# A change to a kernel

A Trainium2 kernel in Tile. Each change is traced through the code before it is run; then its result is given, and at the end why.

## The inputs

From the reference program:

~~~python
kernel_name = 'mk_decoder_postln_d2_seqx_r4_4b9cbd'
~~~

The reference program's inputs, by name, type and shape:

~~~text
x: float32 [8, 256, 256]
ctx_768: float32 [8, 77, 192]
L0_attn_Wq: float32 [256, 256]
L0_attn_Wk: float32 [256, 256]
L0_attn_Wv: float32 [256, 512]
L0_attn_Wg: float32 [256, 512]
L0_attn_gk_w1: float32 [256, 16]
L0_attn_gk_w2: float32 [16, 256]
L0_attn_gk_b2: float32 [256]
L0_attn_g_norm_w: float32 [128]
L0_attn_Wo: float32 [512, 256]
L0_xattn_Wq: float32 [256, 256]
L0_xattn_bq: float32 [256]
L0_xattn_Wkv: float32 [512, 192]
L0_xattn_bkv: float32 [512]
L0_xattn_Wo: float32 [256, 256]
L0_xattn_bo: float32 [256]
L0_ffn_Wg: float32 [256, 8]
L0_ffn_W1: float32 [8, 256, 512]
L0_ffn_W2: float32 [8, 256, 512]
L0_ffn_W3: float32 [8, 512, 256]
L1_attn_Wq: float32 [256, 256]
L1_attn_bq: float32 [256]
L1_attn_Wk: float32 [256, 256]
L1_attn_bk: float32 [256]
L1_attn_Wv: float32 [256, 256]
L1_attn_bv: float32 [256]
L1_attn_Wo: float32 [256, 256]
L1_attn_bo: float32 [256]
L1_xattn_Wq: float32 [256, 256]
L1_xattn_bq: float32 [256]
L1_xattn_Wk: float32 [192, 256]
L1_xattn_bk: float32 [256]
L1_xattn_Wv: float32 [192, 256]
L1_xattn_bv: float32 [256]
L1_xattn_Wo: float32 [256, 256]
L1_xattn_bo: float32 [256]
L1_ffn_gate_w: float32 [8, 256]
L1_ffn_w1: float32 [8, 256, 256]
L1_ffn_b1: float32 [8, 256]
L1_ffn_w2: float32 [8, 256, 256]
L1_ffn_b2: float32 [8, 256]
~~~

## The kernel

This version passes the check below. Parts that the changes do not touch are left out, as marked.

~~~python
from contextlib import ExitStack
import numpy as np
import concourse.bass as bass
import concourse.tile as tile
from concourse import mybir
from concourse._compat import with_exitstack
from concourse.masks import make_identity
F32 = mybir.dt.float32
BF16 = mybir.dt.bfloat16
I32 = mybir.dt.int32
AF = mybir.ActivationFunctionType
ALU = mybir.AluOpType
AX = mybir.AxisListType
PSUM = bass.MemoryType.PSUM
P = 128
B, S, D = 8, 256, 256
NT = B * S
NC = NT // P
NG = NT // 512
KV, DC = 77, 192
H, DH = 16, 16
GH, DV = 4, 128
NE = 8
FF = 512
CAP = int(1.25 * NT / NE)
NB0 = 2 * NT // P + NE - 1
NBS = 2 * NT // P + NE // 2
NS = -(-CAP // P)
NB1 = NE * NS
EPS = 1e-5
BIG = 1e30
LEAST = 1.8048514e-35
WIDTHS = (1, 2, 4, 8, 16, 32, 64, 128)
ORDERED = {mybir.EngineType.PE, mybir.EngineType.Activation, mybir.EngineType.DVE, mybir.EngineType.Pool}
NEAR = 6
@with_exitstack
def decoder_kernel(ctx: ExitStack, tc: tile.TileContext, a, out):
    nc = tc.nc
    cpool = ctx.enter_context(tc.tile_pool(name="const", bufs=1))
    small = ctx.enter_context(tc.tile_pool(name="small", bufs=4))
    ps = ctx.enter_context(tc.tile_pool(name="ps", bufs=8, space=PSUM))
    dram = ctx.enter_context(tc.tile_pool(name="dram", bufs=1, space=bass.MemoryType.DRAM))
    def mm(dst, pairs):
        n = len(pairs)
        for i, (l, r) in enumerate(pairs):
            nc.tensor.matmul(dst, l, r, start=(i == 0), stop=(i == n - 1))
    def load(pool, name, src, shape, pattern=None, eng=None, **kw):
        t = pool.tile(shape, F32, tag=name, name=name)
        (eng or nc.sync).dma_start(out=t, in_=src.rearrange(pattern, **kw) if pattern else src)
        return t
    def load_k(pool, name, src, n, eng=None):
        return load(pool, name, src, [P, src.shape[0] // P, n], "(c p) n -> p c n", p=P, eng=eng)
    def load_192(pool, name, src, n, eng=None):
        t = pool.tile([P, 2, n], F32, tag=name, name=name)
        (eng or nc.sync).dma_start(out=t[:, 0, :], in_=src[0:P, :])
        (eng or nc.sync).dma_start(out=t[0:DC - P, 1, :], in_=src[P:DC, :])
        return t
    def load_row(pool, name, src):
        n = src.shape[0]
        t = pool.tile([P, n], F32, tag=name, name=name)
        nc.gpsimd.dma_start(out=t, in_=src.partition_broadcast(P))
        return t
    def load_col(pool, name, src, eng=None):
        return load(pool, name, src, [P, src.shape[0] // P], "(c p) -> p c", eng, p=P)
    ident = cpool.tile([P, P], F32, tag="ident", name="ident")
    make_identity(nc, ident)
    mhalf = cpool.tile([P, GH], F32, tag="mhalf", name="mhalf")
    nc.gpsimd.memset(mhalf, -0.5)
    ones = cpool.tile([P, P], F32, tag="ones", name="ones")
    nc.gpsimd.memset(ones, 1.0)
    x = cpool.tile([P, NC, D], F32, tag="x", name="x")
    xT = cpool.tile([P, 2, NT], F32, tag="xT", name="xT")
    def load_batch(b):
        nc.sync.dma_start(
            out=x[:, 2 * b:2 * b + 2, :],
            in_=a["x"][S * b:S * (b + 1), :].rearrange("(c p) d -> p c d", p=P),
        )
    load_batch(0)
    def xt(dc, c):
        return xT[:, dc, c * P:(c + 1) * P]
    aw = ctx.enter_context(tc.tile_pool(name="attn_w", bufs=1, reuse_waits="tile"))
    waiting = {}
    def moments(b, y):
        st = small.tile([P, 2, 6], F32, tag="st2", name="st2")
        mv = small.tile([P, 2, 2], F32, tag="mv2", name="mv2")
        rs = small.tile([P, 2], F32, tag="rs2", name="rs2")
        nm = small.tile([P, 2], F32, tag="nm2", name="nm2")
        for c in range(2):
            nc.vector.bn_stats(st[:, c, :], y[:, c, :])
        for c in range(2):
            nc.vector.bn_aggr(mv[:, c, :], st[:, c, :])
        nc.gpsimd.tensor_scalar(rs, mv[:, :, 1], EPS, None, ALU.add)
        nc.gpsimd.tensor_tensor(rs, rs, mhalf[:, 0:2], ALU.pow)
        nc.gpsimd.tensor_scalar(nm, mv[:, :, 0], -1.0, None, ALU.mult)
        nc.gpsimd.tensor_tensor(nm, nm, rs, ALU.mult)
        waiting[b] = y, rs, nm
    def norm(b):
        y, rs, nm = waiting.pop(b)
        for c in range(2):
            nc.scalar.activation(
                x[:, 2 * b + c, :], y[:, c, :], AF.Identity, bias=nm[:, c:c + 1], scale=rs[:, c:c + 1]
            )
    def add_residual(b, p, res, wk):
        y = wk.tile([P, 2, D], F32, tag="y2", name="y2")
        nc.vector.tensor_tensor(y, p, res, ALU.add)
        moments(b, y)
    def keep_rate(n):
        p = ps.tile([P, 512], F32, tag="ps", name="p_none")
        for i in range(n):
            nc.tensor.matmul(p[:, 0:P], ident, ident, start=True, stop=True)
    def turn_batch(b):
        pt = ps.tile([P, 2, 2, P], F32, tag="ps", name="pt_x")
        for c in range(2):
            for dc in range(2):
                nc.tensor.transpose(pt[:, dc, c, :], x[:, 2 * b + c, dc * P:(dc + 1) * P], ident)
        nc.scalar.copy(
            xT[:, :, S * b:S * (b + 1)], pt.rearrange("p k c t -> p k (c t)")
        )
    def round_of(steps, b):
        return [
            (lambda f=f, n=b + ahead, args=args: f(n, *args))
            for f, ahead, *args in steps if 0 <= b + ahead < B
        ]
    def run(calls):
        with tc.manual_schedule(engines=ORDERED):
            for f in calls:
                f()
    def alternate(first, second):
        n, m = len(first), len(second)
        r = [((k + 1) / n, 0, f) for k, f in enumerate(first)] + [((k + 1) / m, 1, f) for k, f in enumerate(second)]
        return [f for _, _, f in sorted(r, key=lambda e: e[:2])]
    def gla(late_loads):
        back = ExitStack()
        bw = back.enter_context(tc.tile_pool(name="gla_bw", bufs=1, side="right", reuse_waits="tile"))
        bk = back.enter_context(tc.tile_pool(name="gla_bk", bufs=2, side="right", reuse_waits="tile"))
        front = ExitStack()
        wp = front.enter_context(tc.tile_pool(name="gla_w", bufs=1, reuse_waits="tile"))
        gp = front.enter_context(tc.tile_pool(name="gla_g", bufs=2, reuse_waits="tile"))
        wk = front.enter_context(tc.tile_pool(name="gla_wk", bufs=2, reuse_waits="tile"))
        w1 = wp.tile([P, 2, 32], F32, tag="w1", name="w1")
        w2 = wp.tile([64, 256], F32, tag="w2", name="w2")
        one = wp.tile([64, 1], F32, tag="one", name="one")
        nc.vector.memset(w1, 0.0)
        nc.vector.memset(w2, 0.0)
        nc.vector.memset(one, 0.0)
        nc.sync.dma_start(
            out=w1[:, :, 0:16], in_=a["L0_attn_gk_w1"].rearrange("(c p) n -> p c n", p=P)
        )
        wq = load_k(wp, "wq", a["L0_attn_Wq"], 256)
        nc.gpsimd.dma_start(out=one[16:17, :], in_=a["c_iota"][0:1, 1:2])
        for i in range(2):
            nc.gpsimd.dma_start(out=w2[32 * i:32 * i + 16, :], in_=a["L0_attn_gk_w2"])
        nc.gpsimd.dma_start(out=w2[16:17, :], in_=a["L0_attn_gk_b2"].unsqueeze(0))
        wkk = load_k(wp, "wkk", a["L0_attn_Wk"], 256)
        gw = load_col(bw, "gw", a["L0_attn_g_norm_w"])
        load_batch(1)
        wv = load_k(wp, "wv", a["L0_attn_Wv"], 512)
        wg = load_k(wp, "wg", a["L0_attn_Wg"], 512)
        near_mask = load(wp, "near", a["c_near"], [P, NEAR, 32], "p (l t) -> p l t", l=NEAR)
        load_batch(2)
        wo = load_k(bw, "wo", a["L0_attn_Wo"], 256)
# ... lines 162 to 164 left out
        def kept(pool, shape, tag, value, n=2):
            r = []
            for i in range(n):
                t = pool.tile(shape, F32, tag=f"{tag}{i}", name=f"{tag}{i}")
                (nc.gpsimd if len(made) % 2 else nc.vector).memset(t, value)
                made.append(t)
                r.append(t)
            return r
        made = []
        halves = {w: kept(wp, [P, S // w, 4], f"halves{w}", 1.0) for w in WIDTHS[:-1]}
        qls, kls, rts, ez = {}, {}, {}, {}
        aTs = kept(bw, [P, 2, 2, P], "aT", 0.0, 4)
        qT, kT, v, gate, bT, po_, on, near_ = {}, {}, {}, {}, {}, {}, {}, {}
        def turn_in(b):
            pt = ps.tile([P, 2, 2, P], F32, tag="ps", name="pt_in")
            for c in range(2):
                for dc in range(2):
                    nc.tensor.transpose(pt[:, dc, c, :], x[:, 2 * b + c, dc * P:(dc + 1) * P], ident)
            nc.scalar.copy(xT[:, :, S * b:S * (b + 1)], pt.rearrange("p k c t -> p k (c t)"))
        def queries_keys(b):
            for name, w, d in (("q", wq, qT), ("k", wkk, kT)):
                d[b] = gp.tile([P, 2, S], F32, tag=name, name=name + "T")
                p = ps.tile([P, 2, S], F32, tag="ps", name="p_" + name)
                for j in range(2):
                    mm(p[:, j, :], [
                        (w[:, dc, j * P:(j + 1) * P], xT[:, dc, S * b:S * (b + 1)]) for dc in range(2)
                    ])
                nc.scalar.activation(
                    d[b].rearrange("p j t -> p (j t)"), p.rearrange("p j t -> p (j t)"),
                    AF.Copy, scale=0.125 if name == "q" else 1.0,
                )
        def low_rank(b):
            p = ps.tile([P, 2, S], F32, tag="ps", name="p_r")
            for dc in range(2):
                mm(p[32 * dc:32 * dc + 32, 0, :], [(w1[:, dc, :], xT[:, dc, S * b:S * (b + 1)])])
            rts[b] = wk.tile([64, S], F32, tag="rt", name="rt")
            nc.scalar.activation(rts[b], p[0:64, 0, :], AF.Identity, bias=one[:, 0:1])
        def decays(b):
            rt = rts.pop(b)
            z = ps.tile([P, 2, S], F32, tag="ps", name="p_z")
            for j in range(2):
                mm(z[:, j, :], [(w2[:, j * P:(j + 1) * P], rt)])
            e = wk.tile([P, 2, S], F32, tag="e", name="e", bufs=1)
            flat = [t.rearrange("p j t -> p (j t)") for t in (e, z)]
            nc.scalar.activation(flat[0], flat[1], AF.Abs)
            nc.scalar.activation(flat[0], flat[0], AF.Exp, scale=-1.0)
            nc.scalar.activation(flat[0], flat[0], AF.Ln, bias=ones[:, 0:1])
            ez[b] = e, z
        def two(b, l):
            return halves[WIDTHS[l]][b % 2][:, :, 1:3]
        def logarithm(b):
            e, z = ez[b]
            nc.vector.scalar_tensor_tensor(e, z, 0.0, e, ALU.min, ALU.subtract)
        def decay(b):
            e, _ = ez.pop(b)
            nc.scalar.activation(
                two(b, 0), e.rearrange("p j t -> p (j t)").rearrange("p (n h) -> p n h", h=2), AF.Exp, scale=1.0 / 16.0
            )
            qls[0, b], kls[1, b] = qT[b], kT[b]
        def levels(b, first, end):
            for l, w in enumerate(WIDTHS[first:end], first):
# ... lines 226 to 230 left out
                for n, d, side in (("q", qls, 1), ("k", kls, 0)):
# ... lines 232 to 235 left out
                    t = d[w, b] = gp.tile([P, 2, P if last else S], F32, tag=f"{n}l{w}", name=f"{n}l{w}")
# ... lines 237 to 248 left out
        def values(b, c):
            if b == B:
                return [lambda: None] * 3
            if c == 0:
                v[b] = bk.tile([P, 2, 512], F32, tag="v", name="v")
            p = ps.tile([P, 512], F32, tag="ps", name="p_v")
            return [
                lambda dc=dc: nc.tensor.matmul(
                    p, xt(dc, 2 * b + c), wv[:, dc, :], start=(dc == 0), stop=(dc == 1)
                ) for dc in range(2)
            ] + [lambda: nc.scalar.copy(v[b][:, c, :], p)]
        def first_values(b, c):
            if b == 0:
                for f in values(b, c):
                    f()
        def gates(b, c):
            if c == 0:
                gate[b] = bk.tile([P, 2, 512], F32, tag="gate", name="gate")
            p = ps.tile([P, 512], F32, tag="ps", name="p_g")
            mm(p, [(xt(dc, 2 * b + c), wg[:, dc, :]) for dc in range(2)])
            nc.scalar.activation(gate[b][:, c, :], p, AF.Silu)
        def near(b, c):
            p = near_[b, c] = [ps.tile([P, 2, NEAR, 32], F32, tag="ps", name="p_near") for _ in range(2)]
# ... lines 272 to 274 left out
            for l in range(NEAR):
# ... lines 276 to 280 left out
                for j in range(2):
                    for i in range(4):
                        ts = slice(c * P + 32 * i, c * P + 32 * i + 32)
                        for h in range(2):
                            r = slice(64 * h, 64 * h + 64)
                            mm(p[h][32 * i:32 * i + 32, j, l, :], [(k[r, j, ts], q[r, j, ts])])
            copy()
        def near_sums(b, c):
            p = near_.pop((b, c))
            m = wk.tile([P, 2, 2, NEAR, 32], F32, tag="m", name="m")
# ... lines 291 to 294 left out
            s = wk.tile([P, 2, 2, 32], F32, tag="s", name="s")
# ... lines 296 to 298 left out
            for i in range(4):
                r = slice(32 * i, 32 * i + 32)
                (nc.gpsimd.tensor_copy if i % 2 else nc.vector.tensor_copy)(aT[r, :, :, r], s[r])
        def far(b, c):
            p = [ps.tile([P, 2, 2, P], F32, tag="ps", name="p_far") for _ in range(2)]
            o = c * P
            for w, s0, s1, t0, t1 in ((64, 0, 64, 64, 128), (32, 0, 64, 32, 64), (32, 64, 128, 96, 128)):
                for j in range(2):
                    for h in range(2):
                        r = slice(64 * h, 64 * h + 64)
                        mm(p[h][s0:s1, 0, j, t0:t1], [
                            (kls[w, b][r, j, o + s0:o + s1], qls[w, b][r, j, o + t0:o + t1])
                        ])
            if c:
                for j in range(2):
                    for h in range(2):
                        r = slice(64 * h, 64 * h + 64)
                        mm(p[h][:, 1, j, :], [(kls[P, b][r, j, :], qls[P, b][r, j, :])])
            aT = aTs[2 * (b % 2) + c]
            for h in range(2):
# ... lines 319 to 321 left out
            if c:
                bT[b] = bk.tile([P, 2, 2, P], F32, tag="bT", name="bT")
                for h in range(2):
                    nc.scalar.copy(bT[b][:, h], p[h][:, 1])
        def outputs(b, c):
            aT = aTs[2 * (b % 2) + c]
            po = ps.tile([P, GH, DV], F32, tag="ps", name="p_o")
            for h in range(GH):
                hv = slice(h * DV, (h + 1) * DV)
                pairs = [(aT[:, h % 2, h // 2, :], v[b][:, c, hv])]
                if c:
                    pairs.append((bT[b][:, h % 2, h // 2, :], v[b][:, 0, hv]))
                mm(po[:, h, :], pairs)
            sq = bk.tile([P, DV], F32, tag="sq", name="sq")
            ss = small.tile([P, GH], F32, tag="ss", name="ss")
            for h in range(GH):
                nc.scalar.activation(sq, po[:, h, :], AF.Square, accum_out=ss[:, h:h + 1])
            nc.gpsimd.tensor_scalar(ss, ss, 1.0 / DV, EPS, ALU.mult, ALU.add)
            nc.gpsimd.tensor_tensor(ss, ss, mhalf, ALU.pow)
            po_[b, c] = po, ss
        def gated(b, c):
            po, ss = po_.pop((b, c))
            on[b, c] = bk.tile([P, GH, DV], F32, tag="on", name="on")
            for h in range(GH):
                nc.vector.scalar_tensor_tensor(
                    on[b, c][:, h, :], po[:, h, :], ss[:, h:h + 1],
                    gate[b][:, c, h * DV:(h + 1) * DV], ALU.mult, ALU.mult,
                )
        def turn(b, c):
            o = on.pop((b, c))
            pt = ps.tile([P, GH, P], F32, tag="ps", name="pt_o")
            for h in range(GH):
                nc.tensor.transpose(pt[:, h, :], o[:, h, :], ident)
            on[b, c, "T"] = oT = bk.tile([P, GH, P], F32, tag="oT", name="oT")
            nc.scalar.copy(oT.rearrange("p h t -> p (h t)"), pt.rearrange("p h t -> p (h t)"))
        def project(b):
            py = ps.tile([P, 2, D], F32, tag="ps", name="p_y")
            for c in range(2):
                oT = on.pop((b, c, "T"))
                mm(py[:, c, :], [(oT[:, h, :], wo[:, h, :]) for h in range(GH)])
            add_residual(b, py, x[:, 2 * b:2 * b + 2, :], bk)
        def project_now(b):
            if b != B - 2:
                project(b)
# ... lines 366 to 394 left out
        def first():
            p = ps.tile([P, 512], F32, tag="ps", name="p_first")
            for i in range(4):
                nc.tensor.transpose(p[:, i * P:(i + 1) * P], ident, ident)
            t = small.tile([P, 1], F32, tag="first", name="first")
            nc.scalar.copy(t, p[:, 0:1])
        run([first])
        for b in range(-2, B - 1):
            run(round_of(steps, b))
            if b == -1:
                nc.gpsimd.tensor_scalar(wo, wo, gw[:, 0:1], None, ALU.mult)
        last = round_of(steps, B - 1)
        n = 9
# ... lines 408 to 410 left out
    def max_buffers(pool):
        r = []
        for i in range(2):
            m = pool.tile([P, 2, 4, 32], BF16, tag=f"mx{i}", name=f"mx{i}", bufs=1)
            nc.gpsimd.memset(m, 0.0)
            r.append(m)
        return r
    class Steps:
        def __init__(self, w, mxs, wk, bk, clamp=None):
            self.wq, self.bq, _, _, _, _, self.wo, self.bo = w
            self.mxs, self.wk, self.bk, self.clamp = mxs, wk, bk, clamp
            self.qT, self.m, self.mT, self.u, self.o, self.y, self.py = {}, {}, {}, {}, {}, {}, {}
        def less(self, b):
            if b not in self.m:
                self.m[b] = self.wk.tile([P, 2, 4, 4], F32, tag="m", name="m")
            return self.m[b]
        def queries(self, b, t):
            if t == 0:
                self.qT[b] = self.wk.tile([P, 2, S], F32, tag="qT", name="qT", bufs=3)
            p = ps.tile([P, S], F32, tag="ps", name="p_q")
            mm(p, [(self.wq[:, dc, t * P:(t + 1) * P], xT[:, dc, S * b:S * (b + 1)]) for dc in range(2)])
            nc.scalar.activation(self.qT[b][:, t, :], p, AF.Identity, bias=self.bq[:, t:t + 1], scale=0.25)
        def parts(self, b):
            m, mx = self.m.pop(b), self.mxs[b % 2]
            if self.clamp is not None:
                nc.vector.tensor_scalar(m, m, -self.clamp, self.clamp - 80.0, ALU.max, ALU.min)
            nc.vector.tensor_copy(mx[:, :, :, 0:4], m)
            nc.vector.tensor_tensor(m, m, mx[:, :, :, 0:4], ALU.subtract)
            nc.vector.tensor_copy(mx[:, :, :, 4:8], m)
            nc.vector.tensor_tensor(mx[:, :, :, 8:12], m, mx[:, :, :, 4:8], ALU.subtract)
        def less_max(self, b):
            mx = self.mxs[b % 2]
            p = ps.tile([P, 2, P], BF16, tag="ps", name="p_mx")
            for c in range(2):
                nc.tensor.transpose(p[:, c, :], mx[:, c].rearrange("p j d -> p (j d)"), identb)
            self.mT[b] = self.wk.tile([P, S], BF16, tag="mT", name="mT")
            nc.scalar.copy(self.mT[b], p.rearrange("p c q -> p (c q)"))
        def shift(self, b, tiles, t, n):
            for a_ in range(2):
                for j in range(4):
                    r = slice(32 * j, 32 * j + 32)
                    nc.tensor.matmul(
                        tiles[j][0:n, a_, :], chosen[r, 2 * t + a_, 0:n], self.mT[b][r, :],
                        start=False, stop=(a_ == 1), skip_group_check=True,
                    )
        def keep(self, b, h, pv):
            if h == 0:
                self.u[b] = self.bk.tile([P, 4, S], F32, tag="u", name="u")
            nc.scalar.copy(
                self.u[b][:, 2 * h:2 * h + 2, :].rearrange("p t q -> p (t q)"),
                pv.rearrange("p t q -> p (t q)"),
            )
        def divide(self, b):
            u = self.u.pop(b)
            o = self.o[b] = self.bk.tile([P, 2, H, DH], F32, tag="o", name="o")
            for c in range(2):
                pt = ps.tile([P, H, 32], F32, tag="ps", name="pt_u")
# ... lines 468 to 472 left out
                rc = small.tile([P, H], F32, tag="rc", name="rc")
# ... lines 474 to 477 left out
        def residual(self, b):
            if self.bo is None:
                self.y[b] = x[:, 2 * b:2 * b + 2, :]
                return
            xb = self.y[b] = self.bk.tile([P, 2, D], F32, tag="xb", name="xb")
            nc.gpsimd.tensor_tensor(
                xb, x[:, 2 * b:2 * b + 2, :], self.bo.unsqueeze(1).broadcast_to([P, 2, D]), ALU.add
            )
        def turn(self, b):
            o = self.o[b]
            pt = ps.tile([P, 2, 2, P], F32, tag="ps", name="pt_o")
            for c in range(2):
                for dc in range(2):
                    nc.tensor.transpose(
                        pt[:, c, dc, :], o[:, c, 8 * dc:8 * dc + 8, :].rearrange("p h d -> p (h d)"), ident
                    )
            oT = self.o[b] = self.bk.tile([P, 2, 2, P], F32, tag="oT", name="oT")
            nc.scalar.copy(oT.rearrange("p c k t -> p (c k t)"), pt.rearrange("p c k t -> p (c k t)"))
        def project(self, b):
            oT = self.o.pop(b)
            py = self.py[b] = ps.tile([P, 2, D], F32, tag="ps", name="p_y")
            for c in range(2):
                mm(py[:, c, :], [(oT[:, c, dc, :], self.wo[:, dc, :]) for dc in range(2)])
        def settle(self, b):
            add_residual(b, self.py.pop(b), self.y.pop(b), self.bk)
    def xcontext(w, ctxT, es):
        wkk, bk, wv, bv = w[2:6]
        kvp = es.enter_context(tc.tile_pool(name="x_kv", bufs=1, reuse_waits="tile"))
        keys = kvp.tile([P, 2, B, 2, KV], F32, tag="keys", name="keys")
        vals = kvp.tile([P, B, H, 32], F32, tag="vals", name="vals")
        nc.gpsimd.memset(vals[:, :, :, DH:32], 1.0)
        def key_part(t, four):
            p = ps.tile([P, 4, KV], F32, tag="ps", name="p_k")
# ... lines 511 to 522 left out
        def value_part(b):
            p = ps.tile([P, D], F32, tag="ps", name="p_v")
            s = slice(b * KV, (b + 1) * KV)
            mm(p[0:KV, :], [(ctxT[:, 0, s], wv[:, 0, :]), (ctxT[0:64, 1, s], wv[0:64, 1, :])])
            nc.vector.tensor_tensor(
                vals[0:KV, b, :, 0:DH],
                p[0:KV, :].rearrange("p (h d) -> p h d", h=H),
                bv[0:KV, :].rearrange("p (h d) -> p h d", h=H), ALU.add,
            )
        def context(b, part):
            if part == 2:
                value_part(b)
            elif b in (0, 2):
                key_part(part, b // 2)
        return context, keys, vals
    def xattn(w, given, clamp, route, es):
        context, keys, vals = given
        wk = es.enter_context(tc.tile_pool(name="x_wk", bufs=2, reuse_waits="tile"))
        st = Steps(w, max_buffers(wk), wk, wk, clamp)
        def maxima(b, c):
            tiles = [ps.tile([P, 4, KV], F32, tag="ps", name="p_s") for _ in range(4)]
            for t in range(2):
                for j in range(4):
                    r = slice(32 * j, 32 * j + 32)
                    mm(tiles[j][:, 2 * t:2 * t + 2, :].rearrange("p a m -> p (a m)"), [(
                        st.qT[b][r, t, c * P:(c + 1) * P],
                        keys[r, t, b, :, :].rearrange("p a m -> p (a m)"),
                    )])
            for j, p in enumerate(tiles):
                nc.vector.tensor_reduce(st.less(b)[:, c, j, :], p, AX.X, ALU.max, negate=True)
        weights = {}
        def weigh(b, t):
            tiles = [ps.tile([P, 2, S], F32, tag="ps", name="p_st") for _ in range(4)]
# ... lines 556 to 563 left out
            e = weights[b, t] = wk.tile([P, 4, 2, S], F32, tag="e", name="e", bufs=2)
# ... lines 565 to 568 left out
        def clip(b, t):
            e = weights[b, t][0:KV]
            nc.vector.tensor_scalar(e, e, LEAST, 1.0, ALU.max, ALU.min)
        def average(b, h):
            pv = ps.tile([P, 2, S], F32, tag="ps", name="p_pv")
            for i in range(2):
                for j in range(4):
                    mm(
                        pv[32 * j:32 * j + 32, i, :],
                        [(vals[0:KV, b, 8 * h + 4 * i + j, :], weights[b, h][0:KV, j, i, :])],
                    )
            st.keep(b, h, pv)
# ... lines 581 to 617 left out
        (store, _), (logits, _), (rank, _) = route(0, 2)[0], route(1, 2)[1], route(2, 2)[1]
# ... lines 619 to 662 left out
    def self_attn(w, masks, bring, add, bias, es, fs):
        wkk, bk, wv, bv = w[2:6]
        tk = es.enter_context(tc.tile_pool(name="s_tk", bufs=2, side="right", reuse_waits="tile"))
        kvp = fs.enter_context(tc.tile_pool(name="s_kv", bufs=1, side="right", reuse_waits="tile"))
        wk = fs.enter_context(tc.tile_pool(name="s_wk", bufs=2, side="right", reuse_waits="tile"))
        st = Steps(w, max_buffers(kvp), wk, tk)
        vals = []
        for i in range(2):
            v = kvp.tile([P, 2, H, 32], F32, tag=f"vals{i}", name=f"vals{i}")
# ... lines 672 to 674 left out
        def keys(b, h):
            if h == 0:
                kTs[b] = wk.tile([P, 2, 2, S], F32, tag="kT", name="kT")
            p = ps.tile([P, S], F32, tag="ps", name="p_k")
            mm(p, [(wkk[:, dc, h * P:(h + 1) * P], xT[:, dc, S * b:S * (b + 1)]) for dc in range(2)])
            for i in range(2):
                nc.scalar.activation(
                    kTs[b][:, h, i, :], p, AF.Identity,
                    bias=bk[:, 2 * i + h:2 * i + h + 1], scale=half[:, i:i + 1],
                )
        def values(b):
            p = ps.tile([P, 2, D], F32, tag="ps", name="p_v")
            for c in range(2):
                mm(p[:, c, :], [(xt(dc, 2 * b + c), wv[:, dc, :]) for dc in range(2)])
            for c in range(2):
                nc.vector.tensor_tensor(
                    vals[b % 2][:, c, :, 0:DH],
                    p[:, c, :].rearrange("p (h d) -> p h d", h=H),
                    bv.rearrange("p (h d) -> p h d", h=H), ALU.add,
                )
        def masked(c, name):
            tiles = [ps.tile([P, 2, S], F32, tag="ps", name=name) for _ in range(4)]
            o = slice((1 - c) * P, (2 - c) * P)
            for j in range(4):
                nc.tensor.matmul(
                    tiles[j][:, :, o], identb, masks[:, c, :].unsqueeze(1).broadcast_to([P, 2, P]),
                    start=True, stop=False, skip_group_check=True,
                )
            return tiles
# ... lines 704 to 716 left out
        def weigh(b, t, c):
            tiles = [ps.tile([P, 2, S], F32, tag="ps", name="p_st") for _ in range(4)]
# ... lines 719 to 727 left out
            for i, p in enumerate(tiles):
                e = wk.tile([P, 2, S], F32, tag="e", name="e", bufs=18)
# ... lines 730 to 737 left out
        def biased(b):
            xb = x[:, 2 * b:2 * b + 2, :]
            nc.gpsimd.tensor_tensor(xb, xb, bias.unsqueeze(1).broadcast_to([P, 2, D]), ALU.add)
        def average(b, h):
            pv = ps.tile([P, 2, S], F32, tag="ps", name="p_pv")
            for i in range(2):
                for j in range(4):
                    mm(pv[32 * j:32 * j + 32, i, :], [
                        (vals[b % 2][:, c, 8 * h + 4 * i + j, :], weights[b, h, j, c][:, i, :])
                        for c in range(2)
                    ])
            st.keep(b, h, pv)
# ... lines 750 to 780 left out
    class Route:
        def __init__(self, layer, wg, pool, work):
            self.layer, self.wg, self.pool, self.work = layer, wg, pool, work
            self.rows = dram.tile([NC, 1 if layer else 2, P, D], F32, tag="rows", name="rows")
# ... lines 785 to 800 left out
        def kept(self, shape, tag, dtype=F32):
            return self.pool.tile([P, *shape], dtype, tag=tag, name=tag)
        def temp(self, shape, tag, dtype=F32, **kw):
            return self.work.tile([P, *shape], dtype, tag=tag, name=tag, **kw)
        def chunks(self, b):
            if b < B - 2:
                return slice(2 * b - 2, 2 * b + 2) if b % 2 else None
            return slice(2 * b, 2 * b + 2)
        def store(self, b):
            for k in range(1 if self.layer else 2):
                nc.sync.dma_start(
                    out=self.rows[2 * b:2 * b + 2, k].rearrange("c p d -> p c d"), in_=x[:, 2 * b:2 * b + 2, :]
                )
        def logits(self, b):
# ... lines 815 to 818 left out
            p = ps.tile([P, 512], F32, tag="ps", name="p_l")
# ... lines 820 to 857 left out
        def count(self, b):
# ... lines 859 to 862 left out
            p = self.p[b] = ps.tile([P, 512], F32, tag="ps", name="p_rank")
# ... lines 864 to 914 left out
        def enter(self, b):
# ... lines 916 to 919 left out
            p = ps.tile([P, 512], F32, tag="ps", name="p_tok")
# ... lines 921 to 928 left out
        def choose(self):
            p = ps.tile([P, 512], F32, tag="ps", name="p_cnt")
# ... lines 931 to 944 left out
        def slots(self):
# ... lines 946 to 952 left out
            p = ps.tile([P, 512], F32, tag="ps", name="p_rank")
# ... lines 954 to 974 left out
            p = ps.tile([P, 512], F32, tag="ps", name="p_tok")
# ... lines 976 to 994 left out
            def places():
                nc.vector.tensor_scalar(none, at, 0.0, 4.0 * NT, ALU.is_lt, ALU.mult)
                nc.vector.tensor_tensor(to, at, none, ALU.add)
            return tok, to, places
        def weigh(self):
# ... lines 1000 to 1004 left out
            pt = ps.tile([P, 512], F32, tag="ps", name="pt_w")
# ... lines 1006 to 1008 left out
            wrows = dram.tile([NT, 1], F32, tag="wrows", name="wrows")
            nc.sync.dma_start(out=wrows.rearrange("(c p) o -> c (p o)", p=P), in_=wT[0:NC, :])
            return wrows
        def plain(self, b):
            moments(b, x[:, 2 * b:2 * b + 2, :])
        def give(self, b):
            y, rs, nm = waiting.pop(b)
            o = self.temp([2, D], "plain", bufs=2)
            for c in range(2):
                nc.scalar.activation(o[:, c, :], y[:, c, :], AF.Identity, bias=nm[:, c:c + 1], scale=rs[:, c:c + 1])
            self.given.append(nc.sync.dma_start(
                out=out[S * b:S * (b + 1), :].rearrange("(c p) d -> p c d", p=P), in_=o
            ))
    def routing(route):
        def steps(i, late):
            return [
                [(lambda b: route().store(b), -late), (lambda b: route().enter(b), -late - 2)],
                [(lambda b: route().count(b), -late - 1), (lambda b: route().logits(b), -late)],
                [(lambda b: route().place(b), -late - 1), (lambda b: route().rank(b), -late)],
                [lambda b: route().plain(b), lambda b: route().give(b)],
            ][i]
        return steps
    def turns(cs):
        return iota[:, 1:1 + 2 * NC].rearrange("p (c k) -> p k c", k=2)[:, :, cs]
    def gather(out, table, index):
        nc.gpsimd.indirect_dma_start(
            out=out, out_offset=None, in_=table,
            in_offset=bass.IndirectOffsetOnAxis(ap=index, axis=0),
        )
    def scatter(table, index, rows, sent):
        s = nc.gpsimd.indirect_dma_start(
            out=table, out_offset=bass.IndirectOffsetOnAxis(ap=index, axis=0), in_=rows, in_offset=None,
        )
        for other in sent:
            tc.declare_no_dep(s.ins, other.ins, reason="no two slots go to one place")
        sent.append(s)
    def load_back(z, rows, sent):
        s = nc.sync.dma_start(out=z, in_=rows)
        for other in sent:
            tc.add_manual_dep(
                s.ins, other.ins.name,
                mybir.DependencyInfo(mybir.DependencyClass.Sync, mybir.DependencyReason.DATA),
                reason="any block may have written these rows",
            )
    def returned(ys, n):
        return ys[0:2 * NT, :].rearrange("(b c k p) d -> b p (c k) d", c=n, k=2, p=P)
    def combine(ys, sent, wgt, wk):
        zs = {}
        def bring(b):
            zs[b] = wk.tile([P, 4, D], F32, tag="z", name="z", bufs=3)
            load_back(zs[b], returned(ys, 2)[b], sent)
        def add(b):
            z = zs.pop(b)
            y = wk.tile([P, 2, D], F32, tag="yc", name="yc")
            for c in range(2):
                n = 2 * b + c
                for k in range(2):
                    nc.vector.scalar_tensor_tensor(
                        y[:, c, :], z[:, 2 * c + k, :], wgt[:, k, n:n + 1], y[:, c, :] if k else x[:, n, :],
                        ALU.mult, ALU.add,
                    )
            moments(b, y)
        return bring, add
    def ffn0(r, w1, w2, w3, ys, dump, meanwhile):
        rows = r.rows.rearrange("c k p d -> (c k p) d")
        with ExitStack() as es:
            es.enter_context(tc.manual_schedule(engines=ORDERED - {mybir.EngineType.Pool}))
            gp = es.enter_context(tc.tile_pool(name="f_g", bufs=1, reuse_waits="tile"))
            entry = ExitStack()
            ep = entry.enter_context(tc.tile_pool(name="f_e", bufs=1, reuse_waits="tile"))
            p = ps.tile([P, 512], F32, tag="ps", name="p_cnt")
            mm(p[:, 0:NE], [(onesb, r.acc[:, NC, :])])
            over = ep.tile([P, NE, NC], F32, tag="over", name="over")
            nb = gp.tile([P, NE], F32, tag="nb", name="nb")
# ... lines 1083 to 1087 left out
            before = ep.tile([P, NE, NE], F32, tag="before", name="before")
            base = gp.tile([P, NE], F32, tag="base", name="base")
            nc.vector.tensor_tensor(before, tri, nb.unsqueeze(1).broadcast_to([P, NE, NE]), ALU.mult)
            nc.vector.tensor_reduce(base, before, AX.X, ALU.add)
            t = ep.tile([P, 2, NC, NE], F32, tag="t", name="t")
            q = gp.tile([P, 2, NC], F32, tag="q", name="q")
# ... lines 1094 to 1099 left out
            pt = ps.tile([P, 512], F32, tag="ps", name="p_tok")
            for k in range(2):
                ob = ep.tile([P, NC, NB0], BF16, tag="ob", name="ob")
                o2 = ep.tile([P, NC, 2, NB0], BF16, tag=f"o2{k}", name="o2")
# ... lines 1104 to 1117 left out
            tf = gp.tile([P, NB0], F32, tag="tf", name="tf")
            tok = gp.tile([P, NB0], I32, tag="tok", name="tok")
            dst = gp.tile([P, NB0], I32, tag="dst", name="dst")
            none = gp.tile([P, NB0], F32, tag="none", name="none")
# ... lines 1122 to 1125 left out
            past = ep.tile([P, NB0, NE], F32, tag="past", name="past")
            be = gp.tile([P, NB0], F32, tag="be", name="be")
            bi = gp.tile([P, NB0], I32, tag="bei", name="bei")
# ... lines 1129 to 1134 left out
            used = gp.tile([P, 1], I32, tag="used", name="used")
# ... lines 1136 to 1138 left out
            wk = es.enter_context(tc.tile_pool(name="f_wk", bufs=3, reuse_waits="tile"))
            def returns():
                nc.vector.scalar_tensor_tensor(none, tf, 0.0, dump, ALU.is_lt, ALU.mult)
                nc.vector.tensor_tensor(dst, tf, none, ALU.add)
                d = gp.tile([P, NC, NE], F32, tag="d", name="d")
                nc.vector.tensor_tensor(d, r.m[:, 0], r.m[:, 1], ALU.subtract)
                nc.vector.tensor_tensor(d, d, r.lg, ALU.mult)
                nc.vector.tensor_reduce(q[:, 0], d, AX.X, ALU.add)
                nc.scalar.activation(wgt[:, 0], q[:, 0], AF.Sigmoid)
                nc.scalar.activation(wgt[:, 1], q[:, 0], AF.Sigmoid, scale=-1.0)
            raw, xgs, ws, hTs, sent = {}, {}, {}, {}, []
            def fetch(i):
                raw[i] = wk.tile([P, D], F32, tag="xg", name="xg", bufs=5)
                gather(raw[i], rows, tok[:, i:i + 1])
            def turn_rows(i):
                g = raw.pop(i)
                pt = ps.tile([P, 512], F32, tag="ps", name="pt_g")
                for dc in range(2):
                    nc.tensor.transpose(pt[:, dc * P:(dc + 1) * P], g[:, dc * P:(dc + 1) * P], ident)
                xgs[i] = wk.tile([P, 2, P], F32, tag="xgT", name="xgT")
                nc.vector.tensor_copy(xgs[i], pt[:, 0:2 * P].rearrange("p (k t) -> p k t", k=2))
            def weights(i):
                w = ws[i] = wk.tile([P, 2, 2 * FF], F32, tag="w", name="w", bufs=2)
                for eng, copy, k, src in (
                    (nc.scalar, nc.scalar.copy, 0, w1), (nc.vector, nc.vector.tensor_copy, 1, w2),
                ):
                    e = eng.value_load(bi[0:1, i:i + 1], min_val=0, max_val=NE - 1)
                    copy(w[:, k, :], src[:, bass.ds(e * (2 * FF), 2 * FF)])
            def hidden(i):
                xg, w = xgs.pop(i), ws.pop(i)
                h = wk.tile([P, FF], F32, tag="h", name="h", bufs=2)
                uv = [ps.tile([P, FF], F32, tag="ps", name="p_" + n) for n in "uv"]
                for k, p in enumerate(uv):
                    for f in range(4):
                        mm(p[:, f * P:(f + 1) * P], [
                            (w[:, k, dc * FF + f * P:dc * FF + (f + 1) * P], xg[:, dc, :]) for dc in range(2)
                        ])
                nc.scalar.activation(h, uv[0], AF.Silu)
                nc.vector.tensor_tensor(h, h, uv[1], ALU.mult)
                hTs[i] = h
            def output(i):
                hT = hTs.pop(i)
                e = nc.tensor.value_load(bi[0:1, i:i + 1], min_val=0, max_val=NE - 1)
                y = ps.tile([P, D], F32, tag="ps", name="p_y")
                for f in range(4):
                    nc.tensor.matmul(
                        y, hT[:, f * P:(f + 1) * P], w3[:, bass.ds(e * (4 * D) + f * D, D)],
                        start=(f == 0), stop=(f == 3),
                    )
                yo = wk.tile([P, D], F32, tag="yo", name="yo")
                nc.vector.tensor_copy(yo, y)
                scatter(ys, dst[:, i:i + 1], yo, sent)
            def blocks(first, end):
                for i in range(first - 4, end + 1):
                    if i == 0:
                        keep_rate(3)
                        returns()
                    if i >= 4 and meanwhile:
                        meanwhile.pop(0)()
                    for f, n in ((fetch, i + 4), (weights, i + 1), (hidden, i), (output, i - 1), (turn_rows, i + 2)):
                        if first <= n < end:
                            f(n)
# ... lines 1201 to 1205 left out
    def ffn1(r, b1, b2, b1r, w1, w2, ys, dump):
        rows = r.rows.rearrange("c k p d -> (c k p) d")
        with ExitStack() as es:
            es.enter_context(tc.manual_schedule(engines=ORDERED - {mybir.EngineType.Pool}))
            gp = es.enter_context(tc.tile_pool(name="m_g", bufs=1, reuse_waits="tile"))
            wk = es.enter_context(tc.tile_pool(name="m_wk", bufs=3, reuse_waits="tile"))
            r.choose()
            unused = gp.tile([P, 1], F32, tag="unused", name="unused")
# ... lines 1214 to 1219 left out
            for i in range(NS):
                own.append(wk.tile([P, D], F32, tag="own", name="own"))
                gather(own[i], rows, tok[:, i:i + 1])
            wrows = r.weigh()
            for i in range(NS):
                wts.append(wk.tile([P, 1], F32, tag="wts", name="wts"))
# ... lines 1226 to 1228 left out
            for i in range(NS):
                p = ps.tile([P, 2, D], F32, tag="ps", name="p_u")
# ... lines 1231 to 1236 left out
            def into(k, i, lT, w):
                for f in range(2):
                    nc.tensor.matmul(
                        sums[i][:, k, :], lT[:, f, :], w[:, bass.ds(e * (2 * D) + f * D, D)],
                        start=False, stop=(f == 1), skip_group_check=True,
                    )
            def turned(t, name):
                pt = ps.tile([P, 512], F32, tag="ps", name="pt_" + name)
                for f in range(2):
                    nc.tensor.transpose(pt[:, f * P:(f + 1) * P], t[:, f * P:(f + 1) * P], ident)
                tT = wk.tile([P, 2, P], F32, tag=name + "T", name=name + "T")
                (nc.scalar.copy if name == "h" else nc.vector.tensor_copy)(
                    tT, pt[:, 0:2 * P].rearrange("p (k t) -> p k t", k=2)
                )
                return tT
# ... lines 1252 to 1256 left out
            for i in range(NS):
                into(0, i, xgT[i], f1)
                hs.append(wk.tile([P, D], F32, tag="h", name="h"))
# ... lines 1260 to 1267 left out
            for i in range(NS):
                y = wk.tile([P, D], F32, tag="y1", name="y1")
                st = small.tile([P, 6], F32, tag="st1", name="st1")
                mv = small.tile([P, 2], F32, tag="mv1", name="mv1")
                rs = small.tile([P, 1], F32, tag="rs1", name="rs1")
# ... lines 1273 to 1289 left out
    def after(s, others):
        for other in others:
            tc.add_manual_dep(
                s.ins, other.ins.name,
                mybir.DependencyInfo(mybir.DependencyClass.Sync, mybir.DependencyReason.DATA),
                reason="it writes the same rows",
            )
    def all_experts(r, b1, b2, w1, w2, ys, dump, rows):
        with ExitStack() as es:
            gp = es.enter_context(tc.tile_pool(name="a_g", bufs=1, reuse_waits="tile"))
            wk = es.enter_context(tc.tile_pool(name="a_wk", bufs=3, reuse_waits="tile"))
# ... lines 1301 to 1306 left out
            src = gp.tile([P, NB1], I32, tag="src", name="src")
            dst = gp.tile([P, NB1], I32, tag="dst", name="dst")
            none = gp.tile([P, NB1], F32, tag="none", name="none")
            at = gp.tile([P, NB1], F32, tag="at", name="at")
            ch = gp.tile([P, NB1], F32, tag="ch", name="ch")
# ... lines 1312 to 1321 left out
            wgt = gp.tile([P, 2, NC], F32, tag="wgt", name="wgt")
            nc.vector.tensor_tensor(r.lg, r.lg, r.keep.unsqueeze(1).broadcast_to([P, NC, NE]), ALU.mult)
            t = gp.tile([P, 2, NC, NE], F32, tag="t", name="t")
# ... lines 1325 to 1328 left out
            for e in range(NE):
                xg = wk.tile([P, 2, NS * P], F32, tag="xgT", name="xgT")
                for i in range(NS):
                    g = wk.tile([P, D], F32, tag="xg", name="xg", bufs=6)
                    gather(g, rows, src[:, NS * e + i:NS * e + i + 1])
                    pt = ps.tile([P, 512], F32, tag="ps", name="pt_g")
# ... lines 1335 to 1339 left out
                hT = wk.tile([P, 2, NS * P], F32, tag="hT", name="hT")
                for f in range(2):
                    u = ps.tile([P, NS * P], F32, tag="ps", name="p_u")
                    mm(u, [(w1[:, e, dc, f * P:(f + 1) * P], xg[:, dc, :]) for dc in range(2)])
                    nc.scalar.activation(hT[:, f, :], u, AF.Silu, bias=b1[:, e, f:f + 1])
                for i in range(NS):
                    y = ps.tile([P, D], F32, tag="ps", name="p_y")
                    yo = wk.tile([P, D], F32, tag="yo", name="yo", bufs=6)
# ... lines 1348 to 1350 left out
            for b in range(B):
                z = wk.tile([P, 4, D], F32, tag="z", name="z")
                load_back(z, returned(ys, 2)[b], sent)
                y = wk.tile([P, 2, D], F32, tag="yc", name="yc")
# ... lines 1355 to 1368 left out
    def attn_weights(pool, n, wide, eng=None):
        lk = load_192 if wide else load_k
        bq = load_col(pool, n + "bq", a[n + "_bq"], eng)
        return (
            load_k(pool, n + "wq", a[n + "_Wq"], D, eng), bq,
            lk(pool, n + "wk", a[n + "_Wk"], D, eng), load_col(pool, n + "bk", a[n + "_bk"], eng),
            lk(pool, n + "wv", a[n + "_Wv"], D, eng), load_row(pool, n + "bv", a[n + "_bv"]),
            load_k(pool, n + "wo", a[n + "_Wo"], D, eng), load_row(pool, n + "bo", a[n + "_bo"]),
        )
    def quarter(w):
        nc.vector.tensor_scalar(w[1], w[1], 0.25, None, ALU.mult)
    def load_experts(t, n, name, chunks):
        for e in range(NE):
            nc.sync.dma_start(
                out=t[:, e * chunks * n:(e + 1) * chunks * n].rearrange("p (k n) -> p k n", k=chunks),
                in_=a[name][e].rearrange("(k p) n -> p k n", p=P),
            )
    ys = dram.tile([2 * NT + P * NB0, D], F32, tag="ys", name="ys")
    right, early = ExitStack(), ExitStack()
    with tc.tile_pool(name="x0_w", bufs=1) as xw:
        lent = {}
        def late_loads():
            lent["ctxT"] = load_192(aw, "ctxT", a["ctx_768"], B * KV)
            w_x0 = attn_weights(xw, "L0_xattn", True)
            lent["tri"] = load(aw, "tri", a["c_tri"], [P, NE, NE], "p (e f) -> p e f", e=NE)
            lent["wg0"] = load_k(aw, "wg0", a["L0_ffn_Wg"], NE)
            lent["wg1"] = load_k(aw, "wg1", a["L1_ffn_gate_w"], NE)
            lent["b1"] = load(aw, "b1", a["L1_ffn_b1"], [P, NE, 2], "e (f p) -> p e f", p=P)
            for n, shape in (("upper", [P, P]), ("iota", [P, P]), ("tid", [P, NC]), ("dump", [P, NB0]),
                             ("half", [P, 2]), ("chosen", [P, 4])):
                lent[n] = load(aw, n, a["c_" + n], shape)
            lent["caps"] = load(aw, "caps", a["c_caps"], [P, 2, 2 * NE], "p (k e) -> p k e", k=2)
            return w_x0
# ... lines 1402 to 1406 left out
        chosen = aw.tile([P, 4, P], BF16, tag="chosenb", name="chosenb")
        nc.vector.tensor_copy(chosen, lent["chosen"].unsqueeze(2).broadcast_to([P, 4, P]))
        identb, onesb, upper, iotab = (
            aw.tile([P, P], BF16, tag=n, name=n) for n in ("identb", "onesb", "upperb", "iotab")
        )
        capb = aw.tile([P, 4 * NE], BF16, tag="capb", name="capb")
# ... lines 1413 to 1417 left out
        with ExitStack() as es:
# ... lines 1419 to 1421 left out
            rp = right.enter_context(tc.tile_pool(name="r0", bufs=1, side="right", reuse_waits="tile"))
            rw = right.enter_context(tc.tile_pool(name="r0_wk", bufs=1, side="right", reuse_waits="tile"))
            r0 = Route(0, wg0, rp, rw)
            f1 = early.enter_context(tc.tile_pool(name="ffn0_w1", bufs=1, side="right", reuse_waits="tile"))
            fw1 = f1.tile([P, NE * 2 * FF], F32, tag="fw1", name="fw1")
            fw2 = f1.tile([P, NE * 2 * FF], F32, tag="fw2", name="fw2")
# ... lines 1428 to 1433 left out
    late = ctx.enter_context(tc.tile_pool(name="late_w", bufs=1, reuse_waits="tile"))
    with tc.tile_pool(name="ffn0_w", bufs=1, side="right", reuse_waits="tile") as fw:
        fw3 = fw.tile([P, NE * 4 * D], F32, tag="fw3", name="fw3")
        load_experts(fw3, D, "L0_ffn_W3", 4)
        masks = late.tile([P, 2, P], BF16, tag="masks", name="masks")
        w_s1, w_x1 = [], []
        def late_load(w, f, n, k, *args):
            return lambda: w.append(f(late, n + k.lower(), a[n + "_" + k], *args))
# ... lines 1442 to 1449 left out
        def last_loads():
            far = load(late, "far", a["c_far"], [P, 2, P], "p (k s) -> p k s", nc.scalar, k=2)
            nc.vector.tensor_copy(masks, far)
            for w in (w_s1, w_x1):
                quarter(w)
# ... lines 1455 to 1457 left out
    with ExitStack() as es:
        ck = right.enter_context(tc.tile_pool(name="c_wk", bufs=2, side="right", reuse_waits="tile"))
# ... lines 1460 to 1474 left out
        rp = right.enter_context(tc.tile_pool(name="r1", bufs=1, side="right", reuse_waits="tile"))
        rw = right.enter_context(tc.tile_pool(name="r1_wk", bufs=2, side="right", reuse_waits="tile"))
        r1 = Route(1, wg1, rp, rw)
        fw = right.enter_context(tc.tile_pool(name="ffn1_w", bufs=1, side="right", reuse_waits="tile"))
        m1 = fw.tile([P, NE, 2, D], F32, tag="m1", name="m1")
        m2 = fw.tile([P, NE, 2, D], F32, tag="m2", name="m2")
# ... lines 1481 to 1484 left out
        b2 = fw.tile([P, NE, D], F32, tag="b2", name="b2")
# ... lines 1486 to 1494 left out
def _constants():
# ... lines 1496 to 1503 left out
    return {
# ... lines 1505 to 1509 left out
        "c_caps": np.ascontiguousarray(np.broadcast_to(np.stack(
            [np.tile(np.arange(NE) * NS * P, 2), np.tile((np.arange(NE) + 1) * NS * P, 2)]
# ... lines 1512 to 1540 left out
def kernel(**inputs):
# ... lines 1542 to 1545 left out
    for name, v in _laid_out(inputs).items():
        arrays[f"in_{name}"] = v
        args[name] = nc.dram_tensor(f"in_{name}", v.shape, mybir.dt.from_np(v.dtype), kind="ExternalInput").ap()
    out = nc.dram_tensor("out_0", (NT, D), F32, kind="ExternalOutput").ap()
# ... lines 1550 to 1554 left out
~~~

## The check

Each version is built for the chip and then run in the instruction-level simulator with its race detector on. The run must end, and the outputs must be finite and agree with the reference within bounds. A version can fail by a data race, a semaphore race, a deadlock, NaN or inf, wrong values, a read of memory that it has not written, or a refusal by the build. The simulator fills memory that was never written with NaN and refuses most reads of bytes that still belong to an earlier tile. Tile gives a tile its slot at its first write; tiles of one tag take their slots in the order in which the code first writes them, while other ready work may be reordered; a deadlock over slots is found when the kernel is built.

## Change 1, to the kernel above

~~~diff
--- before.py
+++ after.py
@@ -138,8 +138,8 @@
         gp = front.enter_context(tc.tile_pool(name="gla_g", bufs=2, reuse_waits="tile"))
         wk = front.enter_context(tc.tile_pool(name="gla_wk", bufs=2, reuse_waits="tile"))
         w1 = wp.tile([P, 2, 32], F32, tag="w1", name="w1")
-        w2 = wp.tile([64, 256], F32, tag="w2", name="w2")
-        one = wp.tile([64, 1], F32, tag="one", name="one")
+        w2 = wp.tile([P, 256], F32, tag="w2", name="w2")
+        one = wp.tile([P, 1], F32, tag="one", name="one")
         nc.vector.memset(w1, 0.0)
         nc.vector.memset(w2, 0.0)
         nc.vector.memset(one, 0.0)
@@ -147,10 +147,18 @@
             out=w1[:, :, 0:16], in_=a["L0_attn_gk_w1"].rearrange("(c p) n -> p c n", p=P)
         )
         wq = load_k(wp, "wq", a["L0_attn_Wq"], 256)
-        nc.gpsimd.dma_start(out=one[16:17, :], in_=a["c_iota"][0:1, 1:2])
         for i in range(2):
-            nc.gpsimd.dma_start(out=w2[32 * i:32 * i + 16, :], in_=a["L0_attn_gk_w2"])
-        nc.gpsimd.dma_start(out=w2[16:17, :], in_=a["L0_attn_gk_b2"].unsqueeze(0))
+            nc.gpsimd.dma_start(out=one[64 * i + 16:64 * i + 17, :], in_=a["c_iota"][0:1, 1:2])
+        for i in range(4):
+            nc.gpsimd.dma_start(
+                out=w2[32 * i:32 * i + 16, i // 2 * P:(i // 2 + 1) * P],
+                in_=a["L0_attn_gk_w2"][:, i // 2 * P:(i // 2 + 1) * P],
+            )
+        for i in range(2):
+            nc.gpsimd.dma_start(
+                out=w2[64 * i + 16:64 * i + 17, i * P:(i + 1) * P],
+                in_=a["L0_attn_gk_b2"].unsqueeze(0)[:, i * P:(i + 1) * P],
+            )
         wkk = load_k(wp, "wkk", a["L0_attn_Wk"], 256)
         gw = load_col(bw, "gw", a["L0_attn_g_norm_w"])
         load_batch(1)
@@ -195,15 +203,15 @@
                 )
         def low_rank(b):
             p = ps.tile([P, 2, S], F32, tag="ps", name="p_r")
-            for dc in range(2):
-                mm(p[32 * dc:32 * dc + 32, 0, :], [(w1[:, dc, :], xT[:, dc, S * b:S * (b + 1)])])
-            rts[b] = wk.tile([64, S], F32, tag="rt", name="rt")
-            nc.scalar.activation(rts[b], p[0:64, 0, :], AF.Identity, bias=one[:, 0:1])
+            for i in range(4):
+                mm(p[32 * i:32 * i + 32, 0, :], [(w1[:, i % 2, :], xT[:, i % 2, S * b:S * (b + 1)])])
+            rts[b] = wk.tile([P, S], F32, tag="rt", name="rt")
+            nc.scalar.activation(rts[b], p[:, 0, :], AF.Identity, bias=one[:, 0:1])
         def decays(b):
             rt = rts.pop(b)
             z = ps.tile([P, 2, S], F32, tag="ps", name="p_z")
             for j in range(2):
-                mm(z[:, j, :], [(w2[:, j * P:(j + 1) * P], rt)])
+                mm(z[:, j, :], [(w2[64 * j:64 * j + 64, j * P:(j + 1) * P], rt[64 * j:64 * j + 64, :])])
             e = wk.tile([P, 2, S], F32, tag="e", name="e", bufs=1)
             flat = [t.rearrange("p j t -> p (j t)") for t in (e, z)]
             nc.scalar.activation(flat[0], flat[1], AF.Abs)
~~~

### Trace

1. The hunks, in order.
   - Hunk 1: `w2` goes from [64, 256] to [P, 256] and `one` from [64, 1] to [P, 1]. Both are in pool `gla_w` with unchanged tags.
   - Hunk 2: `one` gets its constant at partitions 16 and 80. `w2` gets four half-width copies of `gk_w2` at partitions 0, 32, 64 and 96, and two half-width copies of `gk_b2` at partitions 16 and 80.
   - Hunk 3, `low_rank`: four matmuls instead of two fill `p[32 * i:32 * i + 32, 0, :]`. `rt` becomes [P, S], and the activation reads `p[:, 0, :]` with a 128-partition bias.
   - Hunk 3, `decays`: each matmul into `z[:, j, :]` contracts 64 partitions, 0:64 for j=0 and 64:128 for j=1. Before, both contracted partitions 0:64.

2. Space. `w2` holds 256 fp32 per partition, 1024 bytes, before and after. `one` keeps 4 bytes and `rt` 1024 bytes per partition. Only the partition count grows, and the allocator reserves those bytes on all 128 partitions anyway. PSUM tiles `p_r` and `p_z` keep their shapes of 2 x 256 x 4 = 2048 bytes, one bank each. Nothing grows.

3. Are all bytes of `w2` and `one` written before they are read? `nc.vector.memset(w2, 0.0)` and `nc.vector.memset(one, 0.0)` take the whole tiles, now 128 partitions.
   - The DMAs then overwrite parts. For i=0 and 1 the destinations are `w2[0:16, 0:128]` and `w2[32:48, 0:128]`. For i=2 and 3 they are `w2[64:80, 128:256]` and `w2[96:112, 128:256]`.
   - The bias rows are `w2[16:17, 0:128]` and `w2[80:81, 128:256]`. No two destinations overlap.
   - The source `[:, i // 2 * P:(i // 2 + 1) * P]` has 16 x 128 elements, equal to its destination, and `unsqueeze(0)[:, i * P:(i + 1) * P]` is 1 x 128.
   - The order from memset to DMA to matmul is a tracked dependency on the tile. This closes with the full memsets.

4. Is `one` right? `one[64 * i + 16:64 * i + 17, :]` gives partitions 16 and 80, both from `c_iota[0:1, 1:2]`, the element used before. The contents of `_constants` are left out, but the element is unchanged. All other partitions hold 0.0.

5. `low_rank`, run by hand.
   - i=0 writes partitions 0..31 from `w1[:, 0, :]` and `xT[:, 0, ...]`. i=1 writes 32..63 from half 1, i=2 writes 64..95 from half 0, and i=3 writes 96..127 from half 1.
   - K is 128 and M is 32, so these are column tiles at 0, 32, 64 and 96, all of which the Trainium skill's TensorE page permits.
   - Each has start=True. Does one start clear another's bits harmfully? Each clears its own quadrant only, and each is a group of a single matmul, so nothing later accumulates.
   - All four use all 128 array rows, so they differ only in column tile. Different column tiles may write one bank at disjoint partitions. This hunk is sound.

6. The activation reads `p[:, 0, :]`, with 128 partitions x 256 columns, all written by the four matmuls. Columns 16..31 of `w1` are zero from its memset, so rows 16 and 80 of p are 0 and become the constant after the bias. `rt` therefore holds the two partial products and the constant in both halves. The Activation engine reading after the matmuls is a cross-engine dependency, which Tile guards.

7. `decays` by arithmetic.
   - For j=0, `w2[0:64, 0:128]` meets `rt[0:64, :]`: rows 0..15 carry the half-0 product, row 16 the bias and rows 32..47 the half-1 product. The sum is the wanted z for the first 128 channels.
   - For j=1, `w2[64:128, 128:256]` meets `rt[64:128, :]`: rows 64..79, 80 and 96..111 play the same parts.
   - Both operands start at the same partition in each call, 0 or 64, which are legal row positions. As values, z is right if the two writes do not disturb each other.

8. Do the two writes disturb each other? `z = ps.tile([P, 2, S], F32, ...)` is one bank. z[:, 0, :] takes its bytes 0..1023 and z[:, 1, :] its bytes 1024..2047, both over all 128 partitions, so in all four quadrants.
   - j=0 now occupies array rows 0..63 and j=1 rows 64..127, so they are different row tiles. With K=64 at distinct row positions the TensorE runs such matmuls concurrently, starting a few nanoseconds apart.
   - The Trainium skill's PSUM page states that different row tiles cannot access the same PSUM bank at the same time and that software must keep them apart. It reports `PSUM_COLLISION` for two such writes into one bank and quadrant, even when columns differ.

9. Does anything order the two? They come out of consecutive trips of `for j in range(2): mm(z[:, j, :], ...)`, both on the PE queue, and each `mm` with one pair is one matmul.
   - Tile puts no semaphore between these two instructions of the same TensorE queue. Queue order is enough within one row tile, but across these two row tiles, which write one bank, it is not.
   - `manual_schedule` in `run` fixes the order of issue. It does not make the second matmul wait for the first to finish.
   - Before the change both trips used rows 0..63, the same row tile, so the second streamed behind the first through the same rows. That property is what the hunk removes.

10. Does another place show whether sharing a bank this way is tolerated? `near` and `far` work with row ranges `slice(64 * h, 64 * h + 64)` and write `p[h]`, a separate PSUM tile per h. `shift` and `maxima` write `tiles[j]` for row range 32 * j. These lines give each row tile its own bank; `decays` now puts two in one z. The question of step 8 stays open as a failure.

11. Could the half-column offset, or the matmuls' own length, rescue it? Each matmul streams 256 columns, far longer than the start offset between row tiles, so the two overlap in time. The bank is one memory per partition, so disjoint columns give no protection. The conflict is met in every `decays(b)`, from the first batch to b = 7.

12. Remaining reads. The `e`, `logarithm` and `decay` lines are untouched and read z after both matmuls through tracked dependencies. The left-out lines of `levels`, `near` and `far` are not relied on for this.

13. Weighing. Shapes, initialisation, values and space all close. One fault remains: two matmuls from row tiles 0..63 and 64..127 write the same PSUM bank and quadrants with only queue order between them. It occurs on every schedule, since nothing orders the two. The forecast is that the race detector reports a PSUM bank conflict between the two `z` matmuls in the first `decays`.

Verdict before the run: it fails with a data race (chance of passing: 6 in 100).

### Result

The version failed with a data race.

~~~text
PsumBankConflict: PSUM bank conflict (core 0): PE WRITE(p_z_257) and the earlier PE WRITE(p_z_257) both use PSUM bank 3, partitions 0-31, and nothing orders them: the earlier instruction is PE instruction #21 and engine PE is only synchronized with PE instructions through #12. PSUM collision: two Tensor Engine matmuls from different row tiles (stationary operands at SBUF partitions 0 and 64, tiling mode 64x128) write the same PSUM bank quadrant (partitions 0-127 and 0-127) without ordering. The PE array runs different row tiles of one tiling mode concurrently; on trn2 this is NRT error 1004 (PSUM_COLLISION) at 4 or more fp32 columns per matmul and silently wrong sums at 1-2 columns.
Prior Instruction I-258 :  PE Matmult wait:S[Activation_49]>=3 out=[dt.float32@p_z_257_set:[[512, 128], [1, 256]]] in=[dt.float32@rt_238_set:[[256, 64], [1, 256]], dt.float32@w2_101_set:[[256, 64], [1, 128]]] start_tensor_calc=True stop_tensor_calc=True tile_size=(64, 128) tile_position=(0, 0)  update:S[PE_49]++1
Current Instruction I-259 :  PE Matmult wait:S[DMASW4_49]>=16 out=[dt.float32@p_z_257_set+256:[[512, 128], [1, 256]]] in=[dt.float32@rt_238_set+16384:[[256, 64], [1, 256]], dt.float32@w2_101_set+16512:[[256, 64], [1, 128]]] start_tensor_calc=True stop_tensor_calc=True tile_size=(64, 128) tile_position=(64, 0)  update:S[PE_49]++1
~~~

## Trying a fix

Steps 8 and 9 found this fault. I-258 at tile_position (0, 0) and I-259 at (64, 0) both write `p_z_257` in bank 3. The two row tiles need separate banks; one PSUM tile per `j` supplies them and keeps both 64-partition contractions.

~~~diff
--- before.py
+++ after.py
@@ -210,12 +210,13 @@
         def decays(b):
             rt = rts.pop(b)
-            z = ps.tile([P, 2, S], F32, tag="ps", name="p_z")
+            z = [ps.tile([P, S], F32, tag="ps", name="p_z") for _ in range(2)]
             for j in range(2):
-                mm(z[:, j, :], [(w2[64 * j:64 * j + 64, j * P:(j + 1) * P], rt[64 * j:64 * j + 64, :])])
+                mm(z[j], [(w2[64 * j:64 * j + 64, j * P:(j + 1) * P], rt[64 * j:64 * j + 64, :])])
             e = wk.tile([P, 2, S], F32, tag="e", name="e", bufs=1)
-            flat = [t.rearrange("p j t -> p (j t)") for t in (e, z)]
-            nc.scalar.activation(flat[0], flat[1], AF.Abs)
-            nc.scalar.activation(flat[0], flat[0], AF.Exp, scale=-1.0)
-            nc.scalar.activation(flat[0], flat[0], AF.Ln, bias=ones[:, 0:1])
+            flat = e.rearrange("p j t -> p (j t)")
+            for j in range(2):
+                nc.scalar.activation(e[:, j, :], z[j], AF.Abs)
+            nc.scalar.activation(flat, flat, AF.Exp, scale=-1.0)
+            nc.scalar.activation(flat, flat, AF.Ln, bias=ones[:, 0:1])
             ez[b] = e, z
         def two(b, l):
@@ -223,5 +224,6 @@
         def logarithm(b):
             e, z = ez[b]
-            nc.vector.scalar_tensor_tensor(e, z, 0.0, e, ALU.min, ALU.subtract)
+            for j in range(2):
+                nc.vector.scalar_tensor_tensor(e[:, j, :], z[j], 0.0, e[:, j, :], ALU.min, ALU.subtract)
         def decay(b):
             e, _ = ez.pop(b)
~~~

Two live tiles never share a bank, so the concurrent writes no longer meet, and both readers cover each half of `e` once. The new risk is the slot count: `z` holds two of the eight `ps` slots from `decays` to `logarithm`, beside tiles of `near`, `far`, `values` and `outputs`. The left-out step order decides whether a slot deadlock follows; it likely leaves room. SBUF totals do not grow. Chance of passing: 77 in 100.

The patched version passed the check.

The run confirms that one PSUM tile per `j` cures the conflict: the detector accepts both writes, and no slot deadlock follows, which the forecast had to guess from the left-out step order. It was not run on a chip. Both 64-partition contractions stay. The patch gives up one more of the eight `ps` slots from `decays` to `logarithm`, and splits the Abs and the `logarithm` instruction in two. No printed line needs the same mend.

## Why change 1 failed

The deciding rule, stated by the message and by the Trainium skill's PSUM page, is that different row tiles of one tiling mode must not write one bank quadrant at once. The kernel before the change used array rows 0..63 for both trips, so a single row tile, for which issue order suffices.

A chip would be harmed: the page reports error 1004 at 4 or more columns, and here each matmul has 256 (not run on a chip).

The trace in hindsight. Steps 8 and 9 decided it. The result settles step 11's question, since writes 256 columns apart are still refused.

Step 8's "even when columns differ" leans on the page's measurement of disjoint columns, which was made with pairs of different engines; for two row tiles it is the result here that bears it out. Step 12 is false in "`decay` lines are untouched and read z": `e, _ = ez.pop(b)` discards z, and only Abs and `logarithm` read it.

Step 11's "every `decays(b)`" and step 13's "first `decays`" rest on the left-out `steps` list; `p_z_257` is likely the first batch.

To carry over. When a change moves matmul operands from one partition range to several, to use more rows of the array, check that no two row tiles of one tiling mode write the same PSUM bank and quadrant unless a wait or an explicit drain orders the writes; a PSUM tile for each row tile is the simple way. Queue order on TensorE and disjoint columns do not separate them.
